# A change to a kernel

A Trainium2 kernel in Tile for eight cores. Each change is traced through the code before it is run; then its result is given, and at the end why.

## The inputs

From the reference program:

~~~python
kernel_name = 'mk_prb_d1_jaxref_r8_2d1c0c'
~~~

The reference program's inputs, by name, type and shape, before any split over the cores:

~~~text
L0_attn_x: bfloat16 [32, 256, 128]
L0_attn_wq: bfloat16 [16, 128, 8]
L0_attn_bq: bfloat16 [16, 1, 8]
L0_attn_wk: bfloat16 [16, 128, 8]
L0_attn_bk: bfloat16 [16, 1, 8]
L0_attn_wv: bfloat16 [16, 128, 8]
L0_attn_bv: bfloat16 [16, 1, 8]
L0_attn_wo: bfloat16 [128, 128]
L0_attn_bo: bfloat16 [128]
L0_ffn_W_r: bfloat16 [128, 128]
L0_ffn_W_k: bfloat16 [128, 128]
L0_ffn_W_v: bfloat16 [128, 128]
L0_ffn_mu_r: bfloat16 [128]
L0_ffn_mu_k: bfloat16 [128]
~~~

## The kernel

This version passes the check below.

~~~python
import numpy as np
import concourse.bass as bass
from concourse import mybir
from concourse.libnrt import (
    PhysicalAddress,
    get_dma_mask_from_physical,
    logical_to_physical_core_id,
)
F32 = mybir.dt.float32
BF16 = mybir.dt.bfloat16
ACT = mybir.ActivationFunctionType
ALU = mybir.AluOpType
ENG = mybir.EngineType
B, S, C, H, E = 4, 256, 128, 16, 8
EPS = 1e-5
SCALE = 1.0 / float(np.sqrt(E))
UNIT = 3
def input_shard_spec():
    return {"L0_attn_x": (("core_a", "core_b", "hbm"), None, None)}
def kernel(tc, ins, outs):
    nc = tc.nc
    out = outs[0]
    V, G, A, T, SY = nc.vector, nc.gpsimd, nc.scalar, nc.tensor, nc.sync
    const = tc.alloc_tile_pool(name="const", bufs=1)
    work = tc.alloc_tile_pool(name="work", bufs=1)
    ppool = tc.alloc_tile_pool(name="ppool", bufs=6)
    ps_s = tc.alloc_tile_pool(name="ps_s", bufs=2, space=bass.MemoryType.PSUM)
    ps_av = tc.alloc_tile_pool(name="ps_av", bufs=1, space=bass.MemoryType.PSUM)
    ps_m = tc.alloc_tile_pool(name="ps_m", bufs=1, space=bass.MemoryType.PSUM)
    def ct(shape, dt, name):
        return const.tile(shape, dt, name=name)
    x_sb = [ct([128, 2, C], BF16, f"x{b}") for b in range(B)]
    xv = ins["L0_attn_x"].rearrange("b (p j) c -> b p j c", j=2)
    w, bias, raw, mu = {}, {}, {}, {}
    def load_x(eng, b):
        eng.dma_start(out=x_sb[b][:], in_=xv[b])
    def load_w(eng, n):
        w[n] = ct([128, H, E], BF16, n)
        eng.dma_start(out=w[n][:], in_=ins["L0_attn_" + n].rearrange("h d e -> d h e"))
    def load_bias(eng, n):
        bias[n] = ct([128, 1], BF16, n)
        eng.dma_start(out=bias[n][:], in_=ins["L0_attn_" + n].rearrange("h o e -> (h e) o"))
    def load_raw(eng, n, k):
        raw[n] = ct([128, 128], BF16, "raw_" + n)
        eng.dma_start(out=raw[n][:], in_=ins[k][:, :])
    def load_mu(eng, n):
        mu[n] = ct([128, 1], BF16, "mu" + n)
        eng.dma_start(out=mu[n][:], in_=ins["L0_ffn_mu_" + n].rearrange("(c o) -> c o", o=1))
    pat = np.zeros((128, 4), np.float32)
    for p in range(128):
        pat[p, (p % 32) // 8] = 1.0
    mask = ct([128, 4], F32, "mask")
    mh = nc.inline_tensor(pat)
    boB = ct([128, 128], BF16, "boB")
    load_x(SY, 0)
    load_w(A, "wk")
    load_x(SY, 1)
    load_w(SY, "wq")
    load_bias(A, "bk")
    SY.dma_start(out=mask[:], in_=mh[:, :])
    load_bias(SY, "bq")
    load_w(SY, "wv")
    load_bias(SY, "bv")
    load_raw(SY, "wo", "L0_attn_wo")
    load_raw(SY, "wr", "L0_ffn_W_r")
    load_raw(SY, "wkf", "L0_ffn_W_k")
    load_raw(SY, "wvf", "L0_ffn_W_v")
    load_mu(SY, "r")
    load_mu(SY, "k")
    SY.dma_start(out=boB[:], in_=ins["L0_attn_bo"].rearrange("(o c) -> o c", o=1).broadcast_to([128, 128]))
    load_x(SY, 2)
    load_x(SY, 3)
    ident = ct([128, 128], BF16, "ident")
    G.memset(ident[:], 0.0)
    G.affine_select(out=ident[:], in_=ident[:], compare_op=ALU.not_equal, fill=1.0,
                    base=0, pattern=[[-1, 128]], channel_multiplier=1)
    mhalf = ct([128, 2], F32, "mhalf")
    V.memset(mhalf[:], -0.5)
    warm = ct([1, 2], F32, "warm")
    A.activation(warm[:], mhalf[0:1, :], ACT.Exp)
    xnT = [ct([128, 2, 130], BF16, f"xnT{b}") for b in range(B)]
    vaug = [ct([128, 2, H, E + 1], BF16, f"vaug{b}") for b in range(B)]
    for b in range(B):
        V.memset(xnT[b][:, 1, 0:2], 0.0)
        V.memset(vaug[b][:, :, :, E:E + 1], 1.0)
    def cur(b, j):
        return xnT[b][:, j, 2:130]
    def prev(b, j):
        return xnT[b][:, 0, 2:130] if j else xnT[b][:, 1, 1:129]
    def both(b):
        return xnT[b][:, :, 2:130]
    def misc(shape, dt=F32):
        return ps_m.tile(shape, dt, name="misc", tag="misc")
    bqm = ct([128, 1], F32, "bqm")
    xns, mvs, rstds, sts = {}, {}, {}, {}
    def ln_stats(b, j):
        if b not in sts:
            sts[b] = work.tile([128, 2, 6], F32, name=f"st{b}")
        V.bn_stats(out=sts[b][:, j, :], in_=x_sb[b][:, j, :])
    def ln_rstd(b):
        mvs[b] = work.tile([128, 2, 2], F32, name=f"mv{b}")
        for j in range(2):
            V.bn_aggr(out=mvs[b][:, j, :], in_=sts[b][:, j, :])
        ve = work.tile([128, 2], F32, name=f"ve{b}")
        V.tensor_scalar(out=ve[:], in0=mvs[b][:, :, 1], scalar1=EPS, scalar2=None, op0=ALU.add)
        rstds[b] = work.tile([128, 2], F32, name=f"rstd{b}")
        G.tensor_tensor(out=rstds[b][:], in0=ve[:], in1=mhalf[:], op=ALU.pow)
    def ln_xn(b):
        xns[b] = work.tile([128, 2, C], BF16, name=f"xn{b}")
        for j in range(2):
            V.tensor_scalar(out=xns[b][:, j, :], in0=x_sb[b][:, j, :], scalar1=mvs[b][:, j, 0:1],
                            scalar2=rstds[b][:, j:j + 1], op0=ALU.subtract, op1=ALU.mult)
    def ln(b):
        for j in range(2):
            ln_stats(b, j)
        ln_rstd(b)
    def xT(b, extra=(), between=lambda: None):
        xp = misc([128, 2 + len(extra), 128], BF16)
        for j in range(2):
            T.transpose(xp[:, j, :], xns[b][:, j, :], ident[:])
        for n, (ab, j) in enumerate(extra):
            T.transpose(xp[:, 2 + n, :], atts[ab][:, j, :, :].rearrange("p h e -> p (h e)"), ident[:])
        between()
        V.tensor_copy(out=both(b), in_=xp[:, 0:2, :])
        for n, (ab, j) in enumerate(extra):
            keep_attT(xp[:, 2 + n, :], ab, j)
    def keep_attT(ps, b, j):
        attTs[b, j] = work.tile([128, 128], BF16, name=f"attT{b}{j}")
        V.tensor_scalar(out=attTs[b, j][:], in0=ps, scalar1=bias["bv"][:], scalar2=None, op0=ALU.add)
    qT, kT, qm = {}, {}, {}
    def flat(n):
        return w[n][:].rearrange("c h e -> c (h e)")
    def qk(b, between=lambda: None):
        ps = misc([128, 2, 256])
        pq = ps[:, 1, :]
        pk = ps_av.tile([128, 256], F32, name="pk", tag="av")[:] if b == 0 else ps[:, 0, :]
        kT[b] = work.tile([128, 256], BF16, name=f"kT{b}")
        qT[b] = work.tile([128, 256], BF16, name=f"qT{b}")
        qm[b] = work.tile([128, 4, 256], BF16, name=f"qm{b}")
        if b == 0:
            T.matmul(pq, flat("wq"), both(b), start=True, stop=True)
            T.matmul(pk, flat("wk"), both(b), start=True, stop=True)
            A.activation(qm[b][:, 0, :], pq, ACT.Identity, scale=mask[:, 0:1], bias=bqm[:])
            V.tensor_scalar(out=kT[b][:], in0=pk, scalar1=bias["bk"][:], scalar2=None, op0=ALU.add)
            between()
        else:
            T.matmul(pk, flat("wk"), both(b), start=True, stop=True)
            T.matmul(pq, flat("wq"), both(b), start=True, stop=True)
            V.tensor_scalar(out=kT[b][:], in0=pk, scalar1=bias["bk"][:], scalar2=None, op0=ALU.add)
        V.tensor_scalar(out=qT[b][:], in0=pq, scalar1=bias["bq"][:], scalar2=None, op0=ALU.add)
    def masked(b, variants):
        for i in variants:
            V.tensor_scalar(out=qm[b][:, i, :], in0=qT[b][:], scalar1=mask[:, i:i + 1], scalar2=None, op0=ALU.mult)
    th = {}
    zr = {}
    def tanh(r):
        th[r] = work.tile([128, 2, 128], BF16, name=f"th{r}")
        A.activation(th[r][:], zr[r][:], ACT.Tanh, scale=0.5)
    def v_r(v, r):
        ps = misc([128, 2, 2, 128])
        if v is not None:
            for j in range(2):
                T.matmul(ps[:, 0, j, :], cur(v, j), flat("wv"), start=True, stop=True)
        if r is not None:
            for j in range(2):
                T.matmul(ps[:, 1, j, :], cur(r, j), wT["wr", 0][:], start=True, stop=False)
                T.matmul(ps[:, 1, j, :], prev(r, j), wT["wr", 1][:], start=False, stop=True)
        if v is not None:
            V.tensor_copy(out=vaug[v][:, :, :, 0:E], in_=ps[:, 0, :, :].rearrange("p j (h e) -> p j h e", e=E))
        if r is not None:
            zr[r] = work.tile([128, 2, 128], F32, name=f"zr{r}")
            V.tensor_copy(out=zr[r][:], in_=ps[:, 1, :, :])
        return ps
    wT = {}
    def weights():
        omu = {}
        for n in ("r", "k"):
            omu[n] = ct([128, 1], F32, "omu" + n)
            V.tensor_scalar(out=omu[n][:], in0=mu[n][:], scalar1=-1.0, scalar2=1.0, op0=ALU.mult, op1=ALU.add)
        ps = misc([128, 4, 128], BF16)
        names = ("wr", "wkf", "wvf", "wo")
        for c, n in enumerate(names):
            T.transpose(ps[:, c, :], raw[n][:], ident[:])
        for c, n in enumerate(names):
            if n in ("wr", "wkf"):
                k = "r" if n == "wr" else "k"
                wT[n, 0] = ct([128, 128], BF16, n + "T0")
                wT[n, 1] = ct([128, 128], BF16, n + "T1")
                V.tensor_scalar(out=wT[n, 0][:], in0=ps[:, c, :], scalar1=mu[k][:], scalar2=None, op0=ALU.mult)
                V.tensor_scalar(out=wT[n, 1][:], in0=ps[:, c, :], scalar1=omu[k][:], scalar2=None, op0=ALU.mult)
            else:
                wT[n] = ct([128, 128], BF16, n + "T")
                V.tensor_scalar(out=wT[n][:], in0=ps[:, c, :], scalar1=0.5 if n == "wvf" else 1.0,
                                scalar2=None, op0=ALU.mult)
    xbs = {}
    def xb(b):
        xbs[b] = work.tile([128, 2, 128], F32, name=f"xb{b}")
        for j in range(2):
            G.tensor_tensor(out=xbs[b][:, j, :], in0=x_sb[b][:, j, :], in1=boB[:], op=ALU.add)
    kas = {}
    base = {}
    def kf(bs):
        ps = misc([128, 2, 2, 128])
        for n, b in enumerate(bs):
            for j in range(2):
                T.matmul(ps[:, n, j, :], wT["wkf", 0][:], cur(b, j), start=True, stop=False)
                T.matmul(ps[:, n, j, :], wT["wkf", 1][:], prev(b, j), start=False, stop=True)
        krs = []
        for n, b in enumerate(bs):
            kr = work.tile([128, 2, 128], BF16, name=f"kr{b}")
            V.tensor_scalar(out=kr[:], in0=ps[:, n, :, :], scalar1=0.0, scalar2=None, op0=ALU.max)
            krs.append(kr)
        for kr, b in zip(krs, bs):
            kas[b] = work.tile([128, 2, 128], BF16, name=f"ka{b}")
            G.tensor_tensor(out=kas[b][:], in0=kr[:], in1=kr[:], op=ALU.mult)
    def kv(bs):
        ps = misc([128, 2, 2, 128])
        for n, b in enumerate(bs):
            for j in range(2):
                T.matmul(ps[:, n, j, :], kas[b][:, j, :], wT["wvf"][:], start=True, stop=True)
        for n, b in enumerate(bs):
            t1 = work.tile([128, 2, 128], F32, name=f"t1{b}")
            V.scalar_tensor_tensor(out=t1[:], in0=th[b][:], scalar=1.0, in1=ps[:, n, :, :], op0=ALU.add, op1=ALU.mult)
            base[b] = work.tile([128, 2, 128], F32, name=f"base{b}")
            G.tensor_tensor(out=base[b][:], in0=t1[:], in1=xbs[b][:], op=ALU.add)
    obs = [[ct([128, 2, 128], BF16, f"ob{b}")] for b in range(B - 1)]
    obs.append([ct([128, 1, 128], BF16, f"ob{B - 1}_{j}") for j in range(2)])
    atts, attTs = {}, {}
    for b in range(B):
        atts[b] = ct([128, 2, H, E], BF16, f"att{b}")
    def norm(b, js, av, h0=0, h1=H):
        n, a, z = h1 - h0, js[0], js[-1] + 1
        rden = work.tile([128, z - a, n, 1], F32, name=f"rden{b}{a}{h0}")
        V.reciprocal(out=rden[:], in_=av[:, :, :, E:E + 1])
        V.tensor_tensor(out=atts[b][:, a:z, h0:h1, :], in0=av[:, :, :, 0:E],
                        in1=rden[:].broadcast_to([128, z - a, n, E]), op=ALU.mult)
    def attT(which):
        ps = misc([128, len(which), 128], BF16)
        for n, (b, j) in enumerate(which):
            T.transpose(ps[:, n, :], atts[b][:, j, :, :].rearrange("p h e -> p (h e)"), ident[:])
        for n, (b, j) in enumerate(which):
            keep_attT(ps[:, n, :], b, j)
    def oproj(which):
        ps = misc([128, len(which), 2, 128])
        for n, (b, js) in enumerate(which):
            for j in js:
                T.matmul(ps[:, n, j, :], attTs[b, j][:], wT["wo"][:], start=True, stop=True)
        for n, (b, js) in enumerate(which):
            dst = obs[b][0] if b < B - 1 else obs[b][js[0]]
            a, z = js[0], js[-1] + 1
            V.tensor_tensor(out=dst[:], in0=ps[:, n, a:z, :], in1=base[b][:, a:z, :], op=ALU.add)
    J = (0, 1)
    banks = [(b, (4 * g + i,), (0, 1)) for b in range(B - 1) for i in range(4) for g in range(4)]
    banks += [(B - 1, (4 * g + i, 4 * g + i + 1), (st,)) for st in range(2) for i in (0, 2) for g in range(4)]
    units = [banks[k:k + UNIT] for k in range(0, len(banks), UNIT)]
    K = len(units)
    def parts(bank):
        b, hs, sts = bank
        n = 128 * len(sts)
        return [(h, tt, (2 * c + tt) * n, n) for c, h in enumerate(hs) for tt in range(2)]
    def scores(u):
        sp = ps_s.tile([128, UNIT, 512], F32, name="sp", tag="sp")
        work_list = [[(n, bk) + p for p in parts(bk)] for n, bk in enumerate(u)]
        for r in range(max(len(x) for x in work_list)):
            for lst in work_list:
                if r < len(lst):
                    n, (b, hs, sts), h, tt, off, cols = lst[r]
                    g, i = h // 4, h % 4
                    T.matmul(sp[:, n, off:off + cols], kT[b][32 * g:32 * g + 32, tt * 128:(tt + 1) * 128],
                             qm[b][32 * g:32 * g + 32, i, sts[0] * 128:sts[0] * 128 + cols],
                             start=True, stop=True, tile_position=(32 * g, 0))
        return sp
    def exps(u, sp):
        pt = ppool.tile([128, UNIT, 512], BF16, name="pt", tag="pt")
        n = len(u)
        A.activation(pt[:, 0:n, :], sp[:, 0:n, :], ACT.Exp, scale=SCALE)
        return pt
    avs = {}
    def av_bank(n, bank, pt, dst=None):
        b, hs, sts = bank
        if dst is None:
            if b not in avs:
                avs[b] = ps_av.tile([128, 2, H, E + 1], F32, name="av", tag="av")
        for h, tt, off, cols in parts(bank):
            if tt:
                continue
            for c, st in enumerate(sts):
                for t in range(2):
                    o = off + t * cols + c * 128
                    T.matmul(avs[b][:, st, h, :] if dst is None else dst[:, 0, h - hs[0], :],
                             pt[:, n, o:o + 128], vaug[b][:, t, h, :], start=(t == 0), stop=(t == 1))
    J = (0, 1)
    plan = {
        0: lambda: v_r(0, None),
        1: weights,
        2: lambda: xT(1),
        3: lambda: qk(1),
        4: lambda: v_r(1, 0),
        5: lambda: v_r(None, 1),
        6: lambda: xT(2),
        7: lambda: qk(2),
        8: lambda: v_r(2, 2),
        9: lambda: xT(3, [(0, 0), (0, 1)]),
        10: lambda: qk(3),
        11: lambda: v_r(3, 3),
        12: lambda: kf([0, 1]),
        13: lambda: attT([(1, 0), (1, 1)]),
        14: lambda: kv([0, 1]),
        15: lambda: oproj([(0, J), (1, J)]),
        16: lambda: kf([2, 3]),
        18: lambda: kv([2, 3]),
        19: lambda: attT([(2, 0), (2, 1)]),
        20: lambda: oproj([(2, J)]),
        21: lambda: attT([(B - 1, 0)]),
    }
    after = {
        0: [lambda: ln_xn(1)],
        2: [lambda: ln(2)],
        3: [lambda: masked(1, (0, 1))],
        4: [lambda: masked(1, (2, 3)), lambda: xb(0), lambda: xb(1)],
        5: [lambda: ln_xn(2), lambda: ln(3)],
        6: [lambda: ln_xn(3), lambda: tanh(0), lambda: xb(2)],
        7: [lambda: tanh(1), lambda: xb(3)],
        8: [lambda: masked(2, (0, 1))],
        9: [lambda: masked(2, (2, 3))],
        11: [lambda: masked(3, (0, 1))],
        13: [lambda: masked(3, (2, 3)), lambda: tanh(2)],
        14: [lambda: tanh(3)],
    }
    pend = []
    def values(limit_batch):
        done = []
        while pend and pend[0][1][0] <= limit_batch:
            n, bank, pt = pend.pop(0)
            av_bank(n, bank, pt)
            done.append(bank)
        return done
    with tc.manual_schedule(engines={ENG.PE, ENG.Activation, ENG.DVE, ENG.Pool}):
        ln(0)
        ln_xn(0)
        xT(0, between=lambda: [ln_stats(1, j) for j in range(2)])
        V.tensor_tensor(out=bqm[:], in0=bias["bq"][:], in1=mask[:, 0:1], op=ALU.mult)
        qk(0, between=lambda: ln_rstd(1))
        masked(0, (1, 2, 3))
        pts = {}
        for k in range(K):
            sp = scores(units[k])
            if k in plan:
                plan[k]()
            pts[k] = exps(units[k], sp)
            if k >= 2:
                pend += [(n, bk, pts[k - 2]) for n, bk in enumerate(units[k - 2])]
                first = pend[0][1][0]
                done = values(first)
                if done[-1] == banks[16 * first + 15]:
                    norm(first, J, avs[first][:])
                elif first == B - 1 and any(d == banks[16 * (B - 1) + 7] for d in done):
                    norm(B - 1, (0,), avs[B - 1][:, 0:1, :, :])
            for f in after.get(k, []):
                f()
        pend += [(n, bk, pts[K - 2]) for n, bk in enumerate(units[K - 2])]
        values(B - 1)
        norm(B - 1, (1,), avs[B - 1][:, 1:2, 0:H - 2, :], 0, H - 2)
        oproj([(B - 1, (0,))])
        lst = misc([128, 1, 2, E + 1])
        av_bank(0, units[K - 1][0], pts[K - 1], dst=lst)
        norm(B - 1, (1,), lst, H - 2, H)
        attT([(B - 1, 1)])
        oproj([(B - 1, (1,))])
    pieces = [(b, 0, 2) for b in range(B - 1)] + [(B - 1, 0, 1), (B - 1, 1, 1)]
    every = [ct([128, 8, 128 * nj], BF16, f"every{n}") for n, (b, j, nj) in enumerate(pieces)]
    ov = out.rearrange("(r b) (p j) d -> b p r (j d)", b=B, j=2)
    with tc.collective(replica_groups=[list(range(8))], shared_outs=[e[:] for e in every], sems=len(pieces)) as cc:
        for arm in tc.SwitchCoreId([ENG.Pool, ENG.SP]):
            rank = arm.logical % 8
            first = arm.logical - rank
            def phys(r):
                return logical_to_physical_core_id(first + r, arm.node_id_4, trn_type="TRN2")
            if rank == 0:
                cc.wait_entry_barrier(synchronizes=[e[:] for e in every])
                total = sum(bin(get_dma_mask_from_physical(phys(r), phys(0))).count("1") for r in range(1, 8))
                for n, (b, j, nj) in enumerate(pieces):
                    cols = slice(j * 128, (j + nj) * 128)
                    SY.dma_start(out=ov[b][:, 0, cols], in_=obs[b][j][:].rearrange("p j d -> p (j d)"))
                    cc.wait_inc(cc.sems[n], total, acquire=[every[n][:]])
                    SY.dma_start(out=ov[b][:, 1:8, cols], in_=every[n][:, 1:8, :])
            else:
                pa = PhysicalAddress.from_phys(phys(0), node_id=arm.node_id_4)
                for n, (b, j, nj) in enumerate(pieces):
                    cc.remote_dma(every[n][:, rank, :], obs[b][j][:].rearrange("p j d -> p (j d)"),
                                  remote_sem=cc.sems[n], pid=pa.pnc, routing_id=pa.rid,
                                  dma_engine_mask=get_dma_mask_from_physical(phys(rank), phys(0)))
    for p in (ps_m, ps_av, ps_s, ppool, work, const):
        p.release()
~~~

## The check

Each version is built for the chip and then run in the instruction-level simulator with its race detector on. The run must end, and the outputs must be finite and agree with the reference within bounds. A version can fail by a data race, a semaphore race, a deadlock, NaN or inf, wrong values, a read of memory that it has not written, or a refusal by the build. The simulator fills memory that was never written with NaN and refuses most reads of bytes that still belong to an earlier tile. Tile gives a tile its slot at its first write; tiles of one tag take their slots in the order in which the code first writes them, while other ready work may be reordered; a deadlock over slots is found when the kernel is built.

## Change 1, to the kernel above

~~~diff
--- before.py
+++ after.py
@@ -70,6 +70,10 @@
     SY.dma_start(out=boB[:], in_=ins["L0_attn_bo"].rearrange("(o c) -> o c", o=1).broadcast_to([128, 128]))
     load_x(SY, 2)
     load_x(SY, 3)
+    x_q = ct([128, 2, C], BF16, "x_q")
+    xqv = ins["L0_attn_x"].rearrange("b (n p j) c -> b j p n c", j=2, n=2)
+    for j in range(2):
+        SY.dma_start(out=x_q[64 * j:64 * j + 64, :, :], in_=xqv[B - 1, j])
     ident = ct([128, 128], BF16, "ident")
     G.memset(ident[:], 0.0)
     G.affine_select(out=ident[:], in_=ident[:], compare_op=ALU.not_equal, fill=1.0,
@@ -78,17 +82,21 @@
     V.memset(mhalf[:], -0.5)
     warm = ct([1, 2], F32, "warm")
     A.activation(warm[:], mhalf[0:1, :], ACT.Exp)
-    xnT = [ct([128, 2, 130], BF16, f"xnT{b}") for b in range(B)]
+    xnT = [ct([128, 3, 130], BF16, f"xnT{b}") for b in range(B)]
     vaug = [ct([128, 2, H, E + 1], BF16, f"vaug{b}") for b in range(B)]
     for b in range(B):
-        V.memset(xnT[b][:, 1, 0:2], 0.0)
+        V.memset(xnT[b][:, 2, 0:2], 0.0)
         V.memset(vaug[b][:, :, :, E:E + 1], 1.0)
-    def cur(b, j):
-        return xnT[b][:, j, 2:130]
-    def prev(b, j):
-        return xnT[b][:, 0, 2:130] if j else xnT[b][:, 1, 1:129]
     def both(b):
-        return xnT[b][:, :, 2:130]
+        return xnT[b][:, 1:3, 2:130]
+    def pick(b, pair, n):
+        return pair[:, n, :] if b < B - 1 else pair[:, :, 64 * n:64 * n + 64]
+    def cur(b, n):
+        return pick(b, both(b), n)
+    def prev(b, n):
+        if b < B - 1:
+            return xnT[b][:, 1, 2:130] if n else xnT[b][:, 2, 1:129]
+        return pick(b, xnT[b][:].rearrange("c s p -> c (s p)")[:, 1:263].rearrange("c (j p) -> c j p", j=2), n)
     def misc(shape, dt=F32):
         return ps_m.tile(shape, dt, name="misc", tag="misc")
     bqm = ct([128, 1], F32, "bqm")
@@ -122,6 +130,8 @@
             T.transpose(xp[:, 2 + n, :], atts[ab][:, j, :, :].rearrange("p h e -> p (h e)"), ident[:])
         between()
         V.tensor_copy(out=both(b), in_=xp[:, 0:2, :])
+        if b == B - 1:
+            V.tensor_copy(out=xnT[b][:, 0, 0:130], in_=xnT[b][:, 2, 0:130])
         for n, (ab, j) in enumerate(extra):
             keep_attT(xp[:, 2 + n, :], ab, j)
     def keep_attT(ps, b, j):
@@ -160,7 +170,7 @@
         ps = misc([128, 2, 2, 128])
         if v is not None:
             for j in range(2):
-                T.matmul(ps[:, 0, j, :], cur(v, j), flat("wv"), start=True, stop=True)
+                T.matmul(ps[:, 0, j, :], both(v)[:, j, :], flat("wv"), start=True, stop=True)
         if r is not None:
             for j in range(2):
                 T.matmul(ps[:, 1, j, :], cur(r, j), wT["wr", 0][:], start=True, stop=False)
@@ -196,15 +206,16 @@
     def xb(b):
         xbs[b] = work.tile([128, 2, 128], F32, name=f"xb{b}")
         for j in range(2):
-            G.tensor_tensor(out=xbs[b][:, j, :], in0=x_sb[b][:, j, :], in1=boB[:], op=ALU.add)
+            G.tensor_tensor(out=xbs[b][:, j, :], in0=(x_sb[b] if b < B - 1 else x_q)[:, j, :], in1=boB[:], op=ALU.add)
     kas = {}
     base = {}
     def kf(bs):
         ps = misc([128, 2, 2, 128])
         for n, b in enumerate(bs):
             for j in range(2):
-                T.matmul(ps[:, n, j, :], wT["wkf", 0][:], cur(b, j), start=True, stop=False)
-                T.matmul(ps[:, n, j, :], wT["wkf", 1][:], prev(b, j), start=False, stop=True)
+                T.matmul(ps[:, n, j, :], wT["wkf", 0][:], both(b)[:, j, :], start=True, stop=False)
+                pv = xnT[b][:, 1, 2:130] if j else xnT[b][:, 2, 1:129]
+                T.matmul(ps[:, n, j, :], wT["wkf", 1][:], pv, start=False, stop=True)
         krs = []
         for n, b in enumerate(bs):
             kr = work.tile([128, 2, 128], BF16, name=f"kr{b}")
@@ -212,36 +223,38 @@
             krs.append(kr)
         for kr, b in zip(krs, bs):
             kas[b] = work.tile([128, 2, 128], BF16, name=f"ka{b}")
-            G.tensor_tensor(out=kas[b][:], in0=kr[:], in1=kr[:], op=ALU.mult)
+            (G if b < 2 else V).tensor_tensor(out=kas[b][:], in0=kr[:], in1=kr[:], op=ALU.mult)
     def kv(bs):
         ps = misc([128, 2, 2, 128])
         for n, b in enumerate(bs):
             for j in range(2):
-                T.matmul(ps[:, n, j, :], kas[b][:, j, :], wT["wvf"][:], start=True, stop=True)
+                T.matmul(ps[:, n, j, :], pick(b, kas[b][:], j), wT["wvf"][:], start=True, stop=True)
         for n, b in enumerate(bs):
             t1 = work.tile([128, 2, 128], F32, name=f"t1{b}")
             V.scalar_tensor_tensor(out=t1[:], in0=th[b][:], scalar=1.0, in1=ps[:, n, :, :], op0=ALU.add, op1=ALU.mult)
             base[b] = work.tile([128, 2, 128], F32, name=f"base{b}")
-            G.tensor_tensor(out=base[b][:], in0=t1[:], in1=xbs[b][:], op=ALU.add)
+            (G if b < 2 else V).tensor_tensor(out=base[b][:], in0=t1[:], in1=xbs[b][:], op=ALU.add)
     obs = [[ct([128, 2, 128], BF16, f"ob{b}")] for b in range(B - 1)]
     obs.append([ct([128, 1, 128], BF16, f"ob{B - 1}_{j}") for j in range(2)])
     atts, attTs = {}, {}
     for b in range(B):
         atts[b] = ct([128, 2, H, E], BF16, f"att{b}")
-    def norm(b, js, av, h0=0, h1=H):
-        n, a, z = h1 - h0, js[0], js[-1] + 1
-        rden = work.tile([128, z - a, n, 1], F32, name=f"rden{b}{a}{h0}")
+    def norm(b, js, i0=0, i1=4):
+        a, z = js[0], js[-1] + 1
+        av = avs[b][:, a:z, :, :].rearrange("p j (g i) e -> p (j g) i e", i=4)[:, :, i0:i1, :]
+        att = atts[b][:, a:z, :, :].rearrange("p j (g i) e -> p (j g) i e", i=4)[:, :, i0:i1, :]
+        shape = [128, 4 * len(js), i1 - i0, 1]
+        rden = work.tile(shape, F32, name=f"rden{b}{a}{i0}")
         V.reciprocal(out=rden[:], in_=av[:, :, :, E:E + 1])
-        V.tensor_tensor(out=atts[b][:, a:z, h0:h1, :], in0=av[:, :, :, 0:E],
-                        in1=rden[:].broadcast_to([128, z - a, n, E]), op=ALU.mult)
-    def attT(which):
-        ps = misc([128, len(which), 128], BF16)
+        V.tensor_tensor(out=att, in0=av[:, :, :, 0:E], in1=rden[:].broadcast_to(shape[:3] + [E]), op=ALU.mult)
+    def attT(which, ps=None):
+        ps = misc([128, len(which), 128], BF16) if ps is None else ps
         for n, (b, j) in enumerate(which):
             T.transpose(ps[:, n, :], atts[b][:, j, :, :].rearrange("p h e -> p (h e)"), ident[:])
         for n, (b, j) in enumerate(which):
             keep_attT(ps[:, n, :], b, j)
-    def oproj(which):
-        ps = misc([128, len(which), 2, 128])
+    def oproj(which, ps=None):
+        ps = misc([128, len(which), 2, 128]) if ps is None else ps
         for n, (b, js) in enumerate(which):
             for j in js:
                 T.matmul(ps[:, n, j, :], attTs[b, j][:], wT["wo"][:], start=True, stop=True)
@@ -267,7 +280,8 @@
                     n, (b, hs, sts), h, tt, off, cols = lst[r]
                     g, i = h // 4, h % 4
                     T.matmul(sp[:, n, off:off + cols], kT[b][32 * g:32 * g + 32, tt * 128:(tt + 1) * 128],
-                             qm[b][32 * g:32 * g + 32, i, sts[0] * 128:sts[0] * 128 + cols],
+                             qm[b][32 * g:32 * g + 32, i, :] if cols == 256 else
+                             pick(b, qm[b][32 * g:32 * g + 32, i, :].rearrange("e (j p) -> e j p", j=2), sts[0]),
                              start=True, stop=True, tile_position=(32 * g, 0))
         return sp
     def exps(u, sp):
@@ -276,18 +290,17 @@
         A.activation(pt[:, 0:n, :], sp[:, 0:n, :], ACT.Exp, scale=SCALE)
         return pt
     avs = {}
-    def av_bank(n, bank, pt, dst=None):
+    def av_bank(n, bank, pt):
         b, hs, sts = bank
-        if dst is None:
-            if b not in avs:
-                avs[b] = ps_av.tile([128, 2, H, E + 1], F32, name="av", tag="av")
+        if b not in avs:
+            avs[b] = ps_av.tile([128, 2, H, E + 1], F32, name="av", tag="av")
         for h, tt, off, cols in parts(bank):
             if tt:
                 continue
             for c, st in enumerate(sts):
                 for t in range(2):
                     o = off + t * cols + c * 128
-                    T.matmul(avs[b][:, st, h, :] if dst is None else dst[:, 0, h - hs[0], :],
+                    T.matmul(avs[b][:, st, h, :],
                              pt[:, n, o:o + 128], vaug[b][:, t, h, :], start=(t == 0), stop=(t == 1))
     J = (0, 1)
     plan = {
@@ -311,7 +324,6 @@
         18: lambda: kv([2, 3]),
         19: lambda: attT([(2, 0), (2, 1)]),
         20: lambda: oproj([(2, J)]),
-        21: lambda: attT([(B - 1, 0)]),
     }
     after = {
         0: [lambda: ln_xn(1)],
@@ -353,23 +365,32 @@
                 first = pend[0][1][0]
                 done = values(first)
                 if done[-1] == banks[16 * first + 15]:
-                    norm(first, J, avs[first][:])
+                    norm(first, J)
+                elif k == K - 1:
+                    norm(B - 1, (1,), 0, 2)
                 elif first == B - 1 and any(d == banks[16 * (B - 1) + 7] for d in done):
-                    norm(B - 1, (0,), avs[B - 1][:, 0:1, :, :])
+                    norm(B - 1, (0,))
             for f in after.get(k, []):
                 f()
-        pend += [(n, bk, pts[K - 2]) for n, bk in enumerate(units[K - 2])]
-        values(B - 1)
-        norm(B - 1, (1,), avs[B - 1][:, 1:2, 0:H - 2, :], 0, H - 2)
+        attT([(B - 1, 0)])
         oproj([(B - 1, (0,))])
-        lst = misc([128, 1, 2, E + 1])
-        av_bank(0, units[K - 1][0], pts[K - 1], dst=lst)
-        norm(B - 1, (1,), lst, H - 2, H)
-        attT([(B - 1, 1)])
-        oproj([(B - 1, (1,))])
-    pieces = [(b, 0, 2) for b in range(B - 1)] + [(B - 1, 0, 1), (B - 1, 1, 1)]
-    every = [ct([128, 8, 128 * nj], BF16, f"every{n}") for n, (b, j, nj) in enumerate(pieces)]
+        for u in (K - 2, K - 1):
+            pend += [(n, bk, pts[u]) for n, bk in enumerate(units[u])]
+            values(B - 1)
+        norm(B - 1, (1,), 2, 4)
+        attT([(B - 1, 1)], ps_s.tile([128, UNIT, 1024], BF16, name="tail_t", tag="sp")[:, 0:1, 0:128])
+        tail = ps_s.tile([128, UNIT, 512], F32, name="tail", tag="sp")
+        oproj([(B - 1, (1,))], tail[:, 1:2, 0:256].rearrange("p n (j d) -> p n j d", j=2))
+    P64 = 64
+    every = [ct([128, 8, 256], BF16, f"every{n}") for n in range(B - 1)]
+    every += [ct([P64, 8, 256], BF16, f"every{n}") for n in (B - 1, B)]
     ov = out.rearrange("(r b) (p j) d -> b p r (j d)", b=B, j=2)
+    pieces = [(ov[b], obs[b][0][:].rearrange("p j d -> p (j d)"), [(slice(0, 128), slice(0, 256))]) for b in range(B - 1)]
+    pieces += [(ov[B - 1][P64 * n:P64 * n + P64], obs[B - 1][n][:, 0, :],
+                [(slice(P64 * j, P64 * j + P64), slice(128 * j, 128 * j + 128)) for j in range(2)]) for n in range(2)]
+    for dst, src, parts_ in pieces[B - 1:]:
+        for rows, cols in parts_:
+            A.dma_start(out=dst[:, 0, cols], in_=src[rows, :])
     with tc.collective(replica_groups=[list(range(8))], shared_outs=[e[:] for e in every], sems=len(pieces)) as cc:
         for arm in tc.SwitchCoreId([ENG.Pool, ENG.SP]):
             rank = arm.logical % 8
@@ -379,16 +400,17 @@
             if rank == 0:
                 cc.wait_entry_barrier(synchronizes=[e[:] for e in every])
                 total = sum(bin(get_dma_mask_from_physical(phys(r), phys(0))).count("1") for r in range(1, 8))
-                for n, (b, j, nj) in enumerate(pieces):
-                    cols = slice(j * 128, (j + nj) * 128)
-                    SY.dma_start(out=ov[b][:, 0, cols], in_=obs[b][j][:].rearrange("p j d -> p (j d)"))
-                    cc.wait_inc(cc.sems[n], total, acquire=[every[n][:]])
-                    SY.dma_start(out=ov[b][:, 1:8, cols], in_=every[n][:, 1:8, :])
+                for n, (dst, src, parts_) in enumerate(pieces):
+                    if n < B - 1:
+                        SY.dma_start(out=dst[:, 0, :], in_=src)
+                    cc.wait_inc(cc.sems[n], total * len(parts_), acquire=[every[n][:]])
+                    SY.dma_start(out=dst[:, 1:8, :], in_=every[n][:, 1:8, :])
             else:
                 pa = PhysicalAddress.from_phys(phys(0), node_id=arm.node_id_4)
-                for n, (b, j, nj) in enumerate(pieces):
-                    cc.remote_dma(every[n][:, rank, :], obs[b][j][:].rearrange("p j d -> p (j d)"),
-                                  remote_sem=cc.sems[n], pid=pa.pnc, routing_id=pa.rid,
-                                  dma_engine_mask=get_dma_mask_from_physical(phys(rank), phys(0)))
+                for n, (dst, src, parts_) in enumerate(pieces):
+                    for rows, cols in parts_:
+                        cc.remote_dma(every[n][:, rank, cols], src[rows, :],
+                                      remote_sem=cc.sems[n], pid=pa.pnc, routing_id=pa.rid,
+                                      dma_engine_mask=get_dma_mask_from_physical(phys(rank), phys(0)))
     for p in (ps_m, ps_av, ps_s, ppool, work, const):
         p.release()
~~~

### Trace

1. The diff in order.
 - `x_q` [128, 2, 128] BF16, filled by two SY DMAs.
 - `xnT` grows to three slots; the zero pad moves to slot 2; `both`, `cur`, `prev` are rewritten and `pick` is added.
 - `xT` copies slot 2 into slot 0 for batch 3.
 - `v_r` and `kf` use `both`; `xb(3)` reads `x_q`.
 - Squares and `base` of batches 2 and 3 move from Pool to Vector; `kv` uses `pick`.
 - `norm` is regrouped by (j g) and i; `attT` and `oproj` accept a PSUM argument.
 - `scores` takes `pick` for the last batch; `av_bank` loses `dst`.
 - `attT` of unit 21 moves after the loop; `tail_t` and `tail` take tag `sp`.
 - The last pieces become [64, 8, 256], with two remote DMAs per rank, a wait of `total * len(parts_)`, and row-0 stores on the Activation queue.

2. Row order for batch 3. `xT` writes slot 1+j, column 2+p, holding position 2p+j. `pick(3, both, n)` gives (j, p') with p = 64n+p', so result row 64j+p' is position 2(64n+p')+j. `x_q[64 * j:64 * j + 64]` takes `"b (n p j) c -> b j p n c"`, so row 64j+p', column block n is x at (n, p', j). These agree. Each DMA moves [64, 2, 128] on both sides, and together they write all 128 partitions before `xb(3)`.

3. Does `prev(3, n)` give the preceding position? The flat row has 3·130 = 390 elements; 1:263 is 262 = 2·131.
 - j=0: flat 1+p is slot 0, column 1+p, a copy of slot 2's column 1+p, which is j=1 at p-1. At p=0, column 1 holds the zero from `V.memset(xnT[b][:, 2, 0:2], 0.0)`, which the 0:130 copy carries along.
 - j=1: flat 1+131+p = 132+p is slot 1, column 2+p, which is j=0 at p. At p=127 this is flat 259, still in slot 1.
 Slot 0 is written by `V.tensor_copy(out=xnT[b][:, 0, 0:130], in_=xnT[b][:, 2, 0:130])`, after both its sources. Batches 0 to 2 never read slot 0. Predecessors are right.

4. Keys must stay in the order of the values. `kT[3]` comes from `both`, `vaug[3]` from `both(v)[:, j, :]`, so key block t matches value slot t. `kf` uses `both` and the old shift, so `kas[3]` is [hidden, j, p], and `pick(b, kas[b][:], j)` yields rows (j, p') for n. `th[3]` comes from `cur`/`prev` with the same n. `t1`, `xbs[3]` and `base[3]` all have [row, n, d]. Orders match.

5. Is the two-dimensional stationary operand legal? `cur(3, n)` is [128, 2, 64] with steps 130 and 1; `kas` steps are 128 and 1. Both name 128 columns, and dim 0 still supplies the partitions. The Trainium skill's SBUF page allows later dims as element steps along the partition, which these are. The output is [128, 128] in one bank. Whether the builder wants a flat stationary is not on a printed line; the access itself breaks no stated rule.

6. Scores. Batch 3 banks have one st, so `cols` = 128 and `pick` gives [32, 2, 64] = 128 moving columns. First bank 48: heads 0 and 1, offsets 0, 128, 256, 384; full 512. `av_bank` reads `o = off + t * cols` for the same head: 0 and 128, then 256 and 384. Exact.

7. Loop tail. 64 banks in threes give K = 22; unit 21 holds bank 63 alone. At k=20, unit 18 (54, 55, 56) runs: bank 55 is in `done`, so st 0 is normalized. At k=21, unit 19 (57, 58, 59) runs: `done[-1]` is 59, so `elif k == K - 1` takes `norm(B - 1, (1,), 0, 2)`. Banks 56..59 are st=1, i=0, covering i 0 and 1 in all four g. After the loop units 20 and 21 supply banks 60..63, covering i 2 and 3, before `norm(B - 1, (1,), 2, 4)`. Every head is written before it is read.

8. `norm` views. In `av`, j steps 144 and g steps 36, and 4·36 = 144, so (j g) merges. In `atts`, 128 = 4·32 merges. The broadcast shape is [128, 8, 4, 8] for a full batch, [128, 4, 4, 8] for st 0 of the last batch and [128, 4, 2, 8] for each half of its st 1. Only `av` comes from PSUM; `rden` is in SBUF.

9. Tag `sp`. `tail_t` is 3·1024·2 = 6144 bytes, `tail` 3·512·4 = 6144, equal to `sp`: three banks per slot, six in all, plus one each for av and misc, eight. `tail_t` follows sp20 and sp21 and gets sp20's slot once exps(20) has read it; `tail` gets sp21's after exps(21). Both exps are issued earlier in code and depend on neither tail tile. No cycle. `oproj` writes ps[:, 0, 1, :] and reads ps[:, 0, 1:2, :], nothing unwritten. The transpose output is 128 contiguous bf16, an even run starting on a word, which the PSUM page of the Trainium skill says lands correctly.

10. The moved `attT([(B - 1, 0)])` follows k=20's norm, and `oproj` follows it; misc tiles stay in code order. Moving work to Vector places `ka` after both `kr` and `base` after `t1`; all inputs start at partition 0.

11. Exchange. Piece 3+n sends rows 64j..64j+63 to `every[3+n][:, rank, 128j:128j+128]` on 64 partitions, so both halves fill 256 columns for ranks 1..7, and the reader takes 1:8. Increments: each of seven ranks sends two DMAs, each with its mask's count, so the sum is 2·total, and the wait is `total * len(parts_)` = 2·total. For pieces 0..2 it is total·1. The wait is met only when all have landed. Each piece has its own semaphore.

12. Row-0 stores for pieces 3 and 4 now run on every core. `dst[:, 0, cols]` is [64, 128], as is `src[rows, :]`. Do they collide with rank 0's later store? That one names 1:8, disjoint. On other ranks they touch that core's own `out`, which the base kernel leaves unwritten there; nothing printed makes `out` common to cores. Data comes from `obs`, ordered behind `oproj` by tile dependencies.

13. Space: x_q 512, xnT 1040 and every 4096 bytes per partition; the growth is small against pools of this size.

14. No step ends in a failure. The riskiest new accesses are the split stationary operand and the shifted view, the latter closed by `V.tensor_copy(out=xnT[b][:, 0, 0:130], in_=xnT[b][:, 2, 0:130])`; the doubled semaphore count is closed by `total * len(parts_)`. A pass is expected, with a builder refusal or the all-core store as the residue of doubt.

Verdict before the run: it passes the check (chance of passing: 78 in 100).

### Result

The version was refused by the build.

~~~text
AssertionError: matmul: the stationary operand (lhsT) lowers to [[390, 128], [130, 2], [1, 64]], which must be a [K, M] pattern with exactly one free dimension (got 3 dims including the partition dim); slice or rearrange lhsT so its free dims merge (the compiler back end: "RHS AP can only have one free dimension")
~~~

## Trying a fix

The message refuses a matmul whose `lhsT` lowers to `[[390, 128], [130, 2], [1, 64]]`: two free dimensions where one is allowed. The 390 is the partition row of the widened `xnT`, 3 times 130. The pair 130 by 2 and 1 by 64 is `pick(b, both(b), n)` for batch 3, used by `cur(r, j)` in `v_r(3, 3)`. Step 5 left this rule open. The 130-element step cannot merge with a run of 64. The same slip stands in `prev(3, n)`, steps 131 and 1, and in `kv`, where `pick(b, kas[b][:], j)` has steps 128 and 1. A repair must store all three in (j, p) order, so that each half is 128 adjacent elements. The copies keep one full-width matmul per half. The split `qm` view in `scores` is a moving operand, like `both(b)` in `qk`.

~~~diff
--- before.py
+++ after.py
@@ -92,10 +92,12 @@
     def pick(b, pair, n):
         return pair[:, n, :] if b < B - 1 else pair[:, :, 64 * n:64 * n + 64]
+    curq = ct([128, 2, 128], BF16, "curq")
+    prevq = ct([128, 2, 128], BF16, "prevq")
     def cur(b, n):
-        return pick(b, both(b), n)
+        return both(b)[:, n, :] if b < B - 1 else curq[:, n, :]
     def prev(b, n):
         if b < B - 1:
             return xnT[b][:, 1, 2:130] if n else xnT[b][:, 2, 1:129]
-        return pick(b, xnT[b][:].rearrange("c s p -> c (s p)")[:, 1:263].rearrange("c (j p) -> c j p", j=2), n)
+        return prevq[:, n, :]
     def misc(shape, dt=F32):
         return ps_m.tile(shape, dt, name="misc", tag="misc")
@@ -133,4 +135,8 @@
         if b == B - 1:
             V.tensor_copy(out=xnT[b][:, 0, 0:130], in_=xnT[b][:, 2, 0:130])
+            shifted = xnT[b][:].rearrange("c s p -> c (s p)")[:, 1:263].rearrange("c (j p) -> c j p", j=2)
+            for q, pair in ((curq, both(b)), (prevq, shifted)):
+                for n in range(2):
+                    V.tensor_copy(out=q[:, n, :].rearrange("c (j p) -> c j p", j=2), in_=pick(b, pair, n))
         for n, (ab, j) in enumerate(extra):
             keep_attT(xp[:, 2 + n, :], ab, j)
@@ -224,10 +230,15 @@
         for kr, b in zip(krs, bs):
             kas[b] = work.tile([128, 2, 128], BF16, name=f"ka{b}")
-            (G if b < 2 else V).tensor_tensor(out=kas[b][:], in0=kr[:], in1=kr[:], op=ALU.mult)
+            if b < B - 1:
+                (G if b < 2 else V).tensor_tensor(out=kas[b][:], in0=kr[:], in1=kr[:], op=ALU.mult)
+            else:
+                for n in range(2):
+                    V.tensor_tensor(out=kas[b][:, n, :].rearrange("c (j p) -> c j p", j=2),
+                                    in0=pick(b, kr[:], n), in1=pick(b, kr[:], n), op=ALU.mult)
     def kv(bs):
         ps = misc([128, 2, 2, 128])
         for n, b in enumerate(bs):
             for j in range(2):
-                T.matmul(ps[:, n, j, :], pick(b, kas[b][:], j), wT["wvf"][:], start=True, stop=True)
+                T.matmul(ps[:, n, j, :], kas[b][:, j, :], wT["wvf"][:], start=True, stop=True)
         for n, b in enumerate(bs):
             t1 = work.tile([128, 2, 128], F32, name=f"t1{b}")
~~~

Every stationary operand now has one free dimension of step 1: `curq`, `prevq` and `kas[3]` hold 64 elements of j=0 and then 64 of j=1 for each half. The copies are issued at k=9, before `v_r(3, 3)` at k=11, and add 1024 bytes per partition. What remains is what the refusal hid: the partial `norm` views, the tail tiles, the 64-partition exchange and the row-0 stores on all cores. Chance of passing: 76 in 100.

The patched version passed the check.

The run confirms that the refusal is gone and that what it hid passes; it was not made on a chip. The patch cures the fault for the check. It gives up reading the halves in place: four copies and a second squaring instruction go to Vector, and two tiles are added. `prevq` could be filled directly from slots 1 and 2, without the slot 0 copy. Storing the operands was also a choice and not a must: the message bars a split pattern within one lhsT, so two matmuls of 64 adjacent columns each would meet that rule as well. No hunk was tested alone.

## Why change 1 failed

The deciding rule comes from the build's message: the free dims of lhsT must merge into one. Two free dims that each count more than one merge only where the outer step equals the inner step times the inner count. Before the change, `cur`, `prev` and `kas[b][:, j, :]` each gave one run of 128 for every batch. Batches 0 to 2 keep that, `cur` and `kas` through `pair[:, n, :]` and `prev` through its own first branch; only batch 3 lost it.

On a chip. The build refuses this version, so no program exists and nothing reaches a chip.

The trace in hindsight. Step 5 went wrong. It worked out the failing pattern itself, "[128, 2, 64] with steps 130 and 1", then closed with "the access itself breaks no stated rule". The passage it cited answers another question, which dim carries the partitions. The doubt about a flat stationary operand was raised there and left unresolved.

The printed code gave a hint. The passing kernel flattens `wq` and `wk`, which are stationary, through `flat` (`"c h e -> c (h e)"`; it flattens the moving `wv` too), while the moving operand `both(b)` keeps two free dims that do not merge. Every other lhsT there, such as `pt[:, n, o:o + 128]`, is one run.

Step 5 also omitted `prev(3, n)`, which step 3 checked for values only. The refusal that step 14 left as residue was the outcome. Its other doubt, the row-0 stores on all cores, stayed in the patched version, which passed. The other counts hold on recount: 22 units, banks 56 to 59 for the first half norm, 6144 bytes for each tail tile, and `2·total` for the last two semaphores.

To carry over. When a change re-slices a matmul's stationary operand, write out its [step, count] list and check that the free dims merge into one; a two-dim pattern accepted as the moving operand is no evidence for lhsT.
